# Finer layernorm chunk groups, one-group-delayed inverse square roots on VectorE, and a reordered ScalarE start in the head phase

A Trainium2 kernel in raw Bass, reviewed for correctness before it was run.

## The reference

~~~python
import numpy as np
import jax
import jax.numpy as jnp
def _softmax(x, axis=-1):
    return jax.nn.softmax(x, axis=axis)
def _gelu(x):
    return jax.nn.gelu(x, approximate=True)
def _silu(x):
    return jax.nn.silu(x)
def _sigmoid(x):
    return jax.nn.sigmoid(x)
def _layernorm(x, axis=-1, eps=1e-05):
    m = jnp.mean(x, axis=axis, keepdims=True)
    v = jnp.var(x, axis=axis, keepdims=True)
    return (x - m) / jnp.sqrt(v + eps)
def _scatter_add(tgt, idx, src, axis=0):
    return tgt.at[idx].add(src)
def _segment_sum(src, seg, n):
    return jax.ops.segment_sum(src, seg, n)
kernel_name = 'mk_recurrent_d1_jaxref_r4_e008f3'
def setup_inputs(seed: int=0):
    np.random.seed(seed)
    _w = jnp.asarray
    def _L0_attn_setup():
        import jax, jax.numpy as jnp
        import numpy as np
        D_MODEL = 256
        N_STATE = 256
        def _ssm_scan(A, B_x):
            a = jnp.broadcast_to(A, B_x.shape)
            def combine(c1, c2):
                a1, b1 = c1
                a2, b2 = c2
                return (a1 * a2, a2 * b1 + b2)
            _, h = jax.lax.associative_scan(combine, (a, B_x), axis=1)
            return h
        key = jax.random.key(seed)
        k_x, k_A, k_Bw, k_Bb, k_Cw, k_Cb = jax.random.split(key, 6)
        x = jax.random.normal(k_x, (8, 512, D_MODEL), dtype=jnp.float32)
        log_A = jax.random.normal(k_A, (N_STATE,), dtype=jnp.float32) * 0.1 - 1.0
        bnd_B = 1.0 / np.sqrt(D_MODEL)
        B_w = jax.random.uniform(k_Bw, (N_STATE, D_MODEL), minval=-bnd_B, maxval=bnd_B, dtype=jnp.float32)
        B_b = jax.random.uniform(k_Bb, (N_STATE,), minval=-bnd_B, maxval=bnd_B, dtype=jnp.float32)
        bnd_C = 1.0 / np.sqrt(N_STATE)
        C_w = jax.random.uniform(k_Cw, (D_MODEL, N_STATE), minval=-bnd_C, maxval=bnd_C, dtype=jnp.float32)
        C_b = jax.random.uniform(k_Cb, (D_MODEL,), minval=-bnd_C, maxval=bnd_C, dtype=jnp.float32)
        return {'x': x, 'log_A': log_A, 'B_w': B_w, 'B_b': B_b, 'C_w': C_w, 'C_b': C_b}
    _L0_attn_in = _L0_attn_setup()
    def _L0_ffn_setup():
        import jax, jax.numpy as jnp
        import numpy as np
        B, S, H, I, E, TOP_K = (1, 512, 256, 512, 8, 2)
        key = jax.random.key(seed)
        ks = jax.random.split(key, 6)
        x = jax.random.normal(ks[0], (B, S, H), dtype=jnp.float32)
        Wr = jax.random.normal(ks[1], (H, E), dtype=jnp.float32) * (1.0 / np.sqrt(H))
        br = jnp.zeros((E,), dtype=jnp.float32)
        W1 = jax.random.normal(ks[2], (E, H, I), dtype=jnp.float32) * (1.0 / np.sqrt(H))
        W3 = jax.random.normal(ks[3], (E, H, I), dtype=jnp.float32) * (1.0 / np.sqrt(H))
        W2 = jax.random.normal(ks[4], (E, I, H), dtype=jnp.float32) * (1.0 / np.sqrt(I))
        return {'x': x, 'Wr': Wr, 'br': br, 'W1': W1, 'W3': W3, 'W2': W2}
    _L0_ffn_in = _L0_ffn_setup()
    _d = {'L0_attn_x': _L0_attn_in['x'], 'L0_attn_log_A': _L0_attn_in['log_A'], 'L0_attn_B_w': _L0_attn_in['B_w'], 'L0_attn_B_b': _L0_attn_in['B_b'], 'L0_attn_C_w': _L0_attn_in['C_w'], 'L0_attn_C_b': _L0_attn_in['C_b'], 'L0_ffn_Wr': _L0_ffn_in['Wr'], 'L0_ffn_br': _L0_ffn_in['br'], 'L0_ffn_W1': _L0_ffn_in['W1'], 'L0_ffn_W3': _L0_ffn_in['W3'], 'L0_ffn_W2': _L0_ffn_in['W2']}
    _x0 = _d['L0_attn_x']
    _d['L0_attn_x'] = jax.random.normal(jax.random.fold_in(jax.random.key(seed), 1), (8, 1024, 256), dtype=_x0.dtype)
    del _x0
    return _d
def reference(L0_attn_x, L0_attn_log_A, L0_attn_B_w, L0_attn_B_b, L0_attn_C_w, L0_attn_C_b, L0_ffn_Wr, L0_ffn_br, L0_ffn_W1, L0_ffn_W3, L0_ffn_W2):
    def _L0_attn_ref(x, log_A, B_w, B_b, C_w, C_b):
        import jax, jax.numpy as jnp
        import numpy as np
        D_MODEL = 256
        N_STATE = 256
        def _ssm_scan(A, B_x):
            a = jnp.broadcast_to(A, B_x.shape)
            def combine(c1, c2):
                a1, b1 = c1
                a2, b2 = c2
                return (a1 * a2, a2 * b1 + b2)
            _, h = jax.lax.associative_scan(combine, (a, B_x), axis=1)
            return h
        A = jax.nn.sigmoid(log_A)
        B_x = jnp.einsum('btd,nd->btn', x, B_w) + B_b
        h = _ssm_scan(A, B_x)
        y = jnp.einsum('btn,dn->btd', h, C_w) + C_b
        return y
    def _L0_ffn_ref(x, Wr, br, W1, W3, W2):
        import jax, jax.numpy as jnp
        import numpy as np
        B, S, H, I, E, TOP_K = (1, 512, 256, 512, 8, 2)
        logits = jnp.einsum('bsh,he->bse', x, Wr) + br
        routing_weights, expert_indices = jax.lax.top_k(logits, TOP_K)
        routing_weights = jax.nn.softmax(routing_weights, axis=-1)
        c = jnp.sum(jax.nn.one_hot(expert_indices, E, dtype=x.dtype) * routing_weights[..., None], axis=-2)
        gate = jnp.einsum('bsh,ehi->besi', x, W1)
        up = jnp.einsum('bsh,ehi->besi', x, W3)
        h = jax.nn.silu(gate) * up
        y = jnp.einsum('besi,eih->besh', h, W2)
        out = jnp.einsum('bse,besh->bsh', c, y)
        return out
    x = L0_attn_x
    xn = _layernorm(x, axis=-1)
    s = _L0_attn_ref(xn, L0_attn_log_A, L0_attn_B_w, L0_attn_B_b, L0_attn_C_w, L0_attn_C_b)
    g = _silu(_L0_ffn_ref(xn, L0_ffn_Wr, L0_ffn_br, L0_ffn_W1, L0_ffn_W3, L0_ffn_W2))
    x = x + s * g
    return x
_drawn_inputs = setup_inputs
def setup_inputs(seed=0):
    import zlib
    import numpy as np
    out = dict(_drawn_inputs(seed))
    spreads = {'L0_ffn_br': (0.0, 0.293)}
    factors = {'L0_attn_log_A': 64.0, 'L0_attn_B_b': 8.0, 'L0_attn_C_b': 6.491}
    for name, (base, spread) in spreads.items():
        noise = np.random.default_rng([zlib.crc32(name.encode()), seed]).standard_normal(out[name].shape)
        drawn = base * np.exp(spread * noise) if base else spread * noise
        out[name] = jnp.asarray(drawn.astype(out[name].dtype))
    for name, factor in factors.items():
        out[name] = (out[name] * factor).astype(out[name].dtype)
    return out
~~~

## The kernel before

This version passed the check below.

Parts that the change does not touch are left out, as marked.

~~~python
from contextlib import ExitStack, contextmanager
import concourse.bass as bass
from concourse import mybir
P = 128
BATCH, SEQ, D = 8, 1024, 256
E, I = 8, 512
N_STATE = 256
EPS = 1e-5
T = BATCH * SEQ
TILES = T // P
CT = 4
CHUNKS = TILES // CT
CW = CT * P
KD = D // P
ROW = D + 2
KI = I // P
KN = N_STATE // P
TW = 2 * P
EXP_TILES = 2 * T // TW + E - 1
SLOT_TILES = EXP_TILES * TW // P
SLOTS = SLOT_TILES * P
PAIRS = 2 * TILES
W_COLS = 2 * KD * I + KI * D
W3_AT, W2_AT = KD * I, 2 * KD * I
W_PARTS = ((0, KD * I), (W3_AT, KD * I), (W2_AT, KI * D))
LO_AT = W2_AT
LN_GROUPS = ((0, 2), (2, 4), (4, 8), (8, 12), (12, 14), (14, 16))
LN_GROUP = [n for n, (a, b) in enumerate(LN_GROUPS) for c in range(a, b)]
XN_HOME = CHUNKS - 2
DVE_TILES, POOL_TILES, ACT_TILES = (0,), (1,), (2, 3)
Q = 32
LOWEST = -3.0e38
XG_RING, Y_RING, OH_RING = 4, 2, 3
CB_ROWS = (0, 32)
S_BANKS = ((0, 1), (2, 3), (4, 6), (5, 7))
ZERO_PARTS = 4
BX_BEFORE, BX_AFTER = 7, 12
BATCH_TILES = 4
BATCHES = TILES // BATCH_TILES
@contextmanager
def loop(eng, start, end, step):
    with eng.Fori(0, (end - start) // step) as n:
        yield n * step + start
def build(nc, x, log_A, B_w, B_b, C_w, C_b, Wr, br, W1, W3, W2, out):
    f32, f32r, bf16, i32 = mybir.dt.float32, mybir.dt.float32r, mybir.dt.bfloat16, mybir.dt.int32
    ALU, ACT, AX = mybir.AluOpType, mybir.ActivationFunctionType, mybir.AxisListType
    x_v = x.rearrange("b (j p) d -> p (b j) d", p=P)
    out_v = out.rearrange("b (j p) d -> p (b j) d", p=P)
    xn_rows = nc.dram_tensor("xn_rows", [T + TW, ROW], f32).ap()
    xn_v = xn_rows[0:T, 0:D].rearrange("(j p) d -> p j d", p=P)
    weights_v = xn_rows[0:T, D:ROW].rearrange("(j p) k -> p j k", p=P)
    y_rows = nc.dram_tensor("y_rows", [T + TW, D], f32).ap()
    y_v = y_rows[0:T, :].rearrange("(j p) d -> p j d", p=P)
    ctx = ExitStack()
    with ctx:
        def sb(name, shape, dt, where=ctx):
            return where.enter_context(nc.sbuf_tensor(name, shape, dt))
        def sem(name):
            return ctx.enter_context(nc.semaphore(name))
        x_sb = sb("x_sb", [P, TILES, D], f32)
        h_sb = sb("h_sb", [P, BATCH * KN * SEQ], f32)
        ident = sb("ident", [P, P], f32)
        token_idx = sb("token_idx", [P, SLOT_TILES], i32)
        choice_of = sb("choice_of", [P, SLOT_TILES], f32)
        new_expert = sb("new_expert", [P, EXP_TILES], i32)
        weights = sb("weights", [P, TILES, 2], f32)
        A_sb = sb("A_sb", [P, KN], f32)
        Bb_sb = sb("Bb_sb", [P, KN], f32)
        with ExitStack() as head:
            xnT = sb("xnT", [P, CHUNKS, KD, CW], f32, head)
            scratch = sb("scratch", [P, 2 * CT * D], f32, head)
            BwT = sb("BwT", [P, KD, N_STATE], f32, head)
            Wr_sb = sb("Wr_sb", [P, KD, E], f32, head)
            Wr_q = sb("Wr_q", [P, KD, Q], f32, head)
            stats = sb("stats", [P, 4, CT, 6], f32, head)
            meanvar = sb("meanvar", [P, CHUNKS, CT, 2], f32, head)
            rstd = sb("rstd", [P, CHUNKS, CT], f32, head)
            shift = sb("shift", [P, CHUNKS, CT], f32, head)
            br_sb = sb("br_sb", [P, E], f32, head)
            eps_sb = sb("eps_sb", [P, 1], f32, head)
            zero_bf = sb("zero_bf", [P, 2 * SLOT_TILES], bf16, head)
        with ExitStack() as mid:
            raw = sb("raw", [P, W_COLS], f32, mid)
            W_sb = sb("W_sb", [P, 2 * W_COLS], f32r, mid)
            xg = sb("xg", [P, XG_RING, 2, ROW], f32, mid)
            xh = sb("xh", [P, KD * TW], f32r, mid)
            xl = sb("xl", [P, KD * TW], f32r, mid)
            hbuf = sb("hbuf", [P, KI * TW], f32, mid)
            hh = sb("hh", [P, 2, KI * TW], f32r, mid)
            hl = sb("hl", [P, 2, KI * TW], f32r, mid)
            y_sb = sb("y_sb", [P, Y_RING, 2, D], f32, mid)
            y_low = sb("y_low", [P, 2, D], f32, mid)
            w_slot = sb("w_slot", [P, SLOT_TILES], f32, mid)
        with ExitStack() as tail:
            Cw_raw = sb("Cw_raw", [P, KD, N_STATE], f32, tail)
            Cb_raw = sb("Cb_raw", [P, D], f32, tail)
            CwT = sb("CwT", [P, KN * D], f32, tail)
            Cb_rows = sb("Cb_rows", [P, 2 * D], f32r, tail)
# ... lines 99 to 115 left out
        Bw_raw = xnT[:, CHUNKS - 1, 0, :].rearrange("p (k d) -> p k d", k=KN)
        root, newton = xnT[:, CHUNKS - 1, 1, 0:TILES], xnT[:, CHUNKS - 1, 1, TILES:3 * TILES]
        before = late(P)
        ones = late(P)
# ... lines 120 to 147 left out
        bank = [ctx.enter_context(nc.psum_tensor(f"bank{n}", [P, 512], f32)) for n in range(8)]
# ... lines 149 to 159 left out
        BwT_psum, BwT_ready = sem("BwT_psum"), sem("BwT_ready")
        stats_ready, meanvar_ready, root_ready, rstd_ready = sem("stats_ready"), sem("meanvar_ready"), sem("root_ready"), sem("rstd_ready")
        xn_dve_ready, xn_pool_ready, xn_act_ready = sem("xn_dve_ready"), sem("xn_pool_ready"), sem("xn_act_ready")
        xnT_psum, xnT_ready, router_done = sem("xnT_psum"), sem("xnT_ready"), sem("router_done")
        Wr_ready, logitsT_ready, logits_psum = sem("Wr_ready"), sem("logitsT_ready"), sem("logits_psum")
# ... lines 165 to 205 left out
        def _(eng):
            def wait_xn(c):
                eng.wait_ge(xn_dve_ready, c + 1)
                eng.wait_ge(xn_pool_ready, c + 1)
                eng.wait_ge(xn_act_ready, c + 1)
# ... lines 211 to 213 left out
                wait_xn(c)
                eng.dma_start(xn_v[:, c * CT:(c + 1) * CT, :], xn_of(c)).then_inc(xn_stored[c // 2], 16)
            W_v = (W1.rearrange("e (k p) i -> p e k i", p=P), W3.rearrange("e (k p) i -> p e k i", p=P),
                   W2.rearrange("e (k p) d -> p e k d", p=P))
            def zero_rows():
                eng.wait_ge(zeros_ready, 1)
                for n in range(ZERO_PARTS):
                    j = TILES // ZERO_PARTS
                    eng.dma_start(y_v[:, n * j:(n + 1) * j, :], zeros[:, 0:D].unsqueeze(1).broadcast_to([P, j, D])).then_inc(rows_zeroed, 16)
                for rows in (xn_rows, y_rows):
                    cols = rows.shape[1]
                    eng.dma_start(rows[T:T + TW, :].rearrange("(t p) d -> p t d", p=P),
                                  zeros[:, 0:cols].unsqueeze(1).broadcast_to([P, 2, cols])).then_inc(rows_zeroed, 16)
            eng.wait_ge(bx_psum, 2 * 2)
            for e in range(E):
                for n, (at, cols) in enumerate(W_PARTS):
                    if e:
                        eng.wait_ge(w_low[n], e)
                    elif n == 2:
                        zero_rows()
                        eng.wait_ge(rows_zeroed, 16 * (ZERO_PARTS + 2))
                    k = W_v[n].shape[2]
                    eng.dma_start(raw[:, at:at + cols].rearrange("p (k i) -> p k i", k=k), W_v[n][:, e, :, :]).then_inc(raw_loaded[n], 16)
            for n in range(3):
                eng.wait_ge(w_low[n], E)
            eng.dma_start(Cw_raw[:, :, :], C_w.rearrange("(k p) n -> p k n", p=P)).then_inc(c_loaded, 16)
            for row in CB_ROWS:
                eng.dma_start(Cb_raw[row:row + 1, :], C_b.rearrange("(a n) -> a n", a=1)).then_inc(c_loaded, 16)
            eng.wait_ge(tile_done, EXP_TILES)
            for q in range(Y_RING):
                eng.wait_ge(y_stored[q], 32 * len(range(q, EXP_TILES, Y_RING)))
            for c in range(CHUNKS):
                eng.dma_start(yy[:, c, :].rearrange("p (t d) -> p t d", t=CT), y_v[:, c * CT:(c + 1) * CT, :]).then_inc(y_loaded[c], 16)
            for c in range(CHUNKS - 1):
                eng.wait_ge(out_ready, 2 * c + 2)
                eng.dma_start(out_v[:, c * CT:(c + 1) * CT, :], x_sb[:, c * CT:(c + 1) * CT, :]).then_inc(out_stored, 16)
            for n in range(2):
                at = (CHUNKS - 1) * CT + n * CT // 2
                eng.wait_ge(out_ready, 2 * CHUNKS - 1 + n)
                eng.dma_start(out_v[:, at:at + CT // 2, :], x_sb[:, at:at + CT // 2, :]).then_inc(out_stored, 16)
            eng.wait_ge(out_stored, 16 * (CHUNKS + 1))
        @block.gpsimd
        def _(eng):
            done = [0]
            def link(ins):
                done[0] += 1
                ins.then_inc(pool_step, 1)
                eng.wait_ge(pool_step, done[0])
            for m in (ident, before, edge_step):
                eng.memset(m[:, :], 0.0 if m is ident else 1.0).then_inc(pool_step, 1)
            eng.memset(ones, 1.0)
            eng.memset(eps_sb[:, :], EPS)
            eng.memset(zero_bf[:, :], 0.0)
            eng.memset(Wr_q[:, :, :], 0.0)
            eng.iota(iota_two, [[1, SLOT_TILES], [0, 2]], base=0, channel_multiplier=0, allow_small_or_imprecise_dtypes=True)
            eng.iota(iota_f, [[1, SLOT_TILES]], base=0, channel_multiplier=0, allow_small_or_imprecise_dtypes=True)
            eng.iota(token_val, [[0, 1]], base=1, channel_multiplier=1, allow_small_or_imprecise_dtypes=True)
            eng.iota(rank_desc, [[-1, E]], base=E, channel_multiplier=0, allow_small_or_imprecise_dtypes=True)
            done[0] += 3
            eng.wait_ge(pool_step, done[0])
            eng.affine_select(out=ident[:, :], in_=ident[:, :], compare_op=ALU.not_equal, fill=1.0, base=0,
                              pattern=[[-1, P]], channel_multiplier=1)
            eng.affine_select(out=edge_step, in_=edge_step, compare_op=ALU.is_gt, fill=1.0 - TILES, base=P - E,
                              pattern=[[0, 1]], channel_multiplier=-1)
            eng.affine_select(out=before, in_=before, compare_op=ALU.is_gt, fill=0.0, base=0,
                              pattern=[[1, P]], channel_multiplier=-1).then_inc(consts_ready, 1)
            for c in range(CHUNKS):
                wait_apart(eng, rstd_ready, LN_GROUP[c] + 1)
                for t in POOL_TILES:
                    last = eng.tensor_scalar(xn_of(c)[:, t, :], x_sb[:, c * CT + t, :], meanvar[:, c, t, 0:1], rstd[:, c, t:t + 1],
                                             ALU.subtract, ALU.mult)
                last.then_inc(xn_pool_ready, 1)
            eng.wait_ge(bx_psum, 2 * 3)
            eng.memset(zeros, 0.0).then_inc(zeros_ready, 1)
            eng.wait_ge(slots_ready, 1)
            eng.wait_ge(edges_psum, 1)
            tile_no = iota_f[:, 0:EXP_TILES]
            link(eng.tensor_scalar(pool_t, tile_no, starts[:, 1:2], None, ALU.is_equal))
            for e in range(2, E):
                link(eng.tensor_scalar(pool_u, tile_no, starts[:, e:e + 1], float(e), ALU.is_equal, ALU.mult))
                link(eng.tensor_tensor(pool_t, pool_t, pool_u, ALU.add))
            eng.tensor_copy(new_expert[:, :], pool_t).then_inc(tiles_ready, 1)
            eng.wait_ge(cum_psum, 1)
            link(eng.iota(trash, [[0, EXP_TILES], [P, 2]], base=T, channel_multiplier=1, allow_small_or_imprecise_dtypes=True))
            wait_apart(eng, cum_ready, 1)
            link(eng.tensor_scalar(token_step, cum, float(P), -1.0, ALU.mult, ALU.add))
            eng.tensor_tensor(token_step, token_step, trash, ALU.subtract).then_inc(token_step_ready, 1)
            def gather(i):
                for t in range(2):
                    eng.indirect_dma_start(out=xg[:, i % XG_RING, t, :], out_offset=None, in_=xn_rows,
                                           in_offset=bass.IndirectOffsetOnAxis(ap=token_idx[:, 2 * i + t:2 * i + t + 1], axis=0))\
                       .then_inc(xg_loaded[i % XG_RING], 16)
            def scatter(i):
                wait_apart(eng, y_ready, i + 1)
                if i:
                    eng.wait_ge(y_stored[(i - 1) % Y_RING], 32 * ((i - 1) // Y_RING + 1))
                for t in range(2):
                    eng.indirect_dma_start(out=y_rows,
                                           out_offset=bass.IndirectOffsetOnAxis(ap=token_idx[:, 2 * i + t:2 * i + t + 1], axis=0),
                                           in_=y_sb[:, i % Y_RING, t, :], in_offset=None, bounds_check=T + TW - 1, oob_is_err=True,
                                           compute_op=ALU.add)\
                       .then_inc(y_stored[i % Y_RING], 16)
            eng.wait_ge(tables_ready, 1)
            for b in range(BATCH):
                eng.wait_ge(xn_stored[b], 32)
            eng.wait_ge(rows_zeroed, 16 * (ZERO_PARTS + 2))
            eng.wait_ge(bx_psum, 2 * BX_AFTER)
            eng.wait_ge(w_stored, 16)
            for i in range(XG_RING):
                gather(i)
            for i in range(EXP_TILES):
                if i + XG_RING < EXP_TILES:
                    wait_apart(eng, slot_weighed, i + 1)
                    gather(i + XG_RING)
                scatter(i)
        @block.scalar
        def _(eng):
            eng.dma_start(Bw_raw, B_w.rearrange("(k p) d -> p k d", p=P)).then_inc(bw_loaded, 16)
            eng.dma_start(Wr_sb[:, :, :], Wr.rearrange("(k p) e -> p k e", p=P)).then_inc(small_loaded, 16)
            eng.dma_start(A_sb[:, :], log_A.rearrange("(m p) -> p m", p=P), allow_slow_non_contiguous=True).then_inc(small_loaded, 16)
            eng.dma_start(Bb_sb[:, :], B_b.rearrange("(m p) -> p m", p=P), allow_slow_non_contiguous=True).then_inc(small_loaded, 16)
            eng.dma_start(br_sb[:, :], br.rearrange("(a e) -> a e", a=1).broadcast_to([P, E])).then_inc(small_loaded, 16)
            def keep_xnT(c):
                eng.wait_ge(xnT_psum, c + 1)
                for k in range(KD):
                    last = eng.activation(xnT[:, c, k, :], bank[c % 2 * 2 + k][:, :], ACT.Copy)
                last.then_inc(xnT_ready, 1)
            def keep_logits(g):
                eng.wait_ge(router_done, g + 1)
                if g >= 2:
                    eng.wait_ge(logits_psum, g - 1)
                eng.activation(logitsT[:, g % 2 * CW:(g % 2 + 1) * CW], ps_logitsT[:, :], ACT.Copy).then_inc(logitsT_ready, 1)
            def take_root(n):
                a, b = LN_GROUPS[n]
                eng.wait_ge(meanvar_ready, n + 1)
                eng.activation(root[:, a * CT:b * CT].rearrange("p (c t) -> p c t", t=CT), meanvar[:, a:b, :, 1], ACT.Sqrt,
                               bias=eps_sb[:, :]).then_inc(root_ready, 1)
            def scale_xn(c):
                eng.wait_ge(rstd_ready, LN_GROUP[c] + 1)
                for t in ACT_TILES:
                    last = eng.activation(xn_of(c)[:, t, :], x_sb[:, c * CT + t, :], ACT.Identity,
                                          scale=rstd[:, c, t:t + 1], bias=shift[:, c, t:t + 1])
                last.then_inc(xn_act_ready, 1)
            eng.wait_ge(consts_ready, 1)
            take_root(0)
            eng.wait_ge(BwT_psum, 1)
            eng.activation(BwT[:, :, :], bank[5][:, :].rearrange("p (k n) -> p k n", k=KD), ACT.Copy).then_inc(BwT_ready, 1)
            eng.wait_ge(small_loaded, 64)
            eng.activation(Wr_q[:, :, 0:E], Wr_sb[:, :, :], ACT.Copy).then_inc(Wr_ready, 1)
            for c in range(CHUNKS):
                scale_xn(c)
                if c:
                    keep_xnT(c - 1)
                if c + 1 < CHUNKS and LN_GROUP[c + 1] > LN_GROUP[c]:
                    take_root(LN_GROUP[c + 1])
                if c >= 7 and c % 4 == 3:
                    keep_logits(c // 4 - 1)
            keep_xnT(CHUNKS - 1)
            keep_logits(CHUNKS // 4 - 1)
            def keep_bx(c0, q, m):
                eng.wait_ge(bx_psum, 2 * (c0 + q) + m + 1)
                if q == m == 0 and c0 < XN_HOME:
                    eng.wait_ge(xn_stored[c0 // 2], 32)
                eng.activation(h_half(c0, q)[:, m, :], bank[2 * q + m][:, :], ACT.Identity,
                               bias=Bb_sb[:, m:m + 1]).then_inc(bx_ready, 1)
            for c in range(BX_BEFORE):
                if c == 2:
                    eng.wait_ge(top2_ready, 1)
                    eng.activation(weights[:, :, 1], m2, ACT.Exp).then_inc(ratio_ready, 1)
                if c == 3:
                    eng.activation(A_sb[:, :], A_sb[:, :], ACT.Sigmoid).then_inc(A_ready, 1)
                    eng.wait_ge(weights_ready, 1)
                    eng.dma_start(weights_v, weights[:, :, :], allow_slow_non_contiguous=True).then_inc(w_stored, 16)
                for m in range(KN):
                    keep_bx(c // 2 * 2, c % 2, m)
            for c in range(BX_BEFORE, BX_AFTER):
                for m in range(KN):
                    keep_bx(c // 2 * 2, c % 2, m)
            def high(n):
                eng.activation(w_part(n, 0), raw_part(n), ACT.Copy).then_inc(w_high[n], 1)
            def next_expert(i):
                return eng.value_load(new_expert[0:1, bass.ds(i, 1)], min_val=0, max_val=E - 1)
            def high_if(e, n):
                with eng.If(e > 0):
                    eng.wait_ge(raw_loaded[n], e * 16 + 16)
                    high(n)
            eng.wait_ge(table_psum, 1)
            for n in range(3):
                eng.wait_ge(raw_loaded[n], 16)
                high(n)
            for c in range(BX_AFTER, CHUNKS):
                if c == CHUNKS - 2:
                    eng.wait_ge(tables_ready, 1)
                    eng.wait_ge(tiles_ready, 1)
                for m in range(KN):
                    keep_bx(c // 2 * 2, c % 2, m)
            def x_high(i):
                eng.wait_ge(xT_psum, i + 1)
                eng.activation(xh[:, :], ps_xT[:, :], ACT.Copy).then_inc(xh_ready, 1)
            def silu(i, n):
                if not isinstance(i, int) or i:
                    eng.wait_ge(hl_ready, 2 * i + (n - 1))
                eng.wait_ge(gate_psum, 2 * i + (n + 1))
                eng.activation(hbuf[:, n * 512:(n + 1) * 512], ps_gate[n][:, :], ACT.Silu).then_inc(silu_ready, 1)
            def h_high(i, r, n):
                eng.wait_ge(h_ready, 2 * i + (n + 1))
                eng.activation(hh[:, r, n * 512:(n + 1) * 512], hbuf[:, n * 512:(n + 1) * 512], ACT.Copy).then_inc(hh_ready, 1)
            def keep_y_low(i):
                eng.wait_ge(slot_weighed, i + 1)
                for t in range(2):
                    eng.activation(y_low[:, t, :], ps_y[t][:, D:2 * D], ACT.Identity, scale=w_slot[:, bass.ds(2 * i + t, 1)]).then_inc(y_low_ready, 1)
            def keep_C():
                eng.wait_ge(c_loaded, 48)
                eng.activation(Cb_hi[CB_ROWS[1]:CB_ROWS[1] + 1, :], Cb_raw[CB_ROWS[1]:CB_ROWS[1] + 1, :], ACT.Copy).then_inc(Cb_hi_ready, 1)
                eng.wait_ge(rows_cleared, 1)
                for n in range(2):
                    eng.activation(Cb_rows[0:1, n * D:(n + 1) * D], Cb_raw[0:1, :], ACT.Copy).then_inc(Cb_ready, 1)
                eng.wait_ge(CwT_psum, 1)
                eng.activation(CwT[:, :], bank[6][:, :], ACT.Copy).then_inc(CwT_ready, 1)
            def expert_step(i, r, y=True, gate=True, xT=True):
                if y:
                    e = next_expert(i)
                if xT:
                    e_next = next_expert(i + 2)
                if y:
                    eng.wait_ge(tile_done, i)
                    keep_y_low(i - 1)
                    high_if(e, 2)
                if not gate:
                    keep_C()
                    return
                for n in range(2):
                    silu(i + 1, n)
                if xT:
                    high_if(e_next, 0)
                h_high(i + 1, 1 - r, 0)
                if xT:
                    x_high(i + 2)
                    high_if(e_next, 1)
                h_high(i + 1, 1 - r, 1)
            x_high(0)
            expert_step(-1, 1, y=False)
            expert_step(0, 0, y=False)
            for i in range(1, 3):
                expert_step(i, i % 2)
            with loop(eng, 3, EXP_TILES - 2, 2) as i0:
                for n in range(2):
                    expert_step(i0 + n, (n + 1) % 2)
            last = EXP_TILES - 1
            expert_step(last - 1, 1, xT=False)
            expert_step(last, 0, gate=False, xT=False)
            eng.wait_ge(tile_done, EXP_TILES)
            keep_y_low(last)
            for c in range(CHUNKS):
                eng.wait_ge(y_loaded[c], 16)
                eng.activation(yy[:, c, :], yy[:, c, :], ACT.Silu).then_inc(g_ready, 1)
        @block.vector
        def _(eng):
            done = [0]
            def link(ins, between=lambda: None):
                done[0] += 1
                ins.then_inc(dve_step, 1)
                between()
                eng.wait_ge(dve_step, done[0])
            def moments(c, between):
                eng.wait_ge(x_loaded[c], 16)
                for t in range(CT):
                    last = eng.bn_stats(stats[:, c % 4, t, :], x_sb[:, c * CT + t, :])
                last.then_inc(stats_ready, 1)
                between()
                wait_apart(eng, stats_ready, c + 1)
                for t in range(CT):
                    last = eng.bn_aggr(meanvar[:, c, t, :], stats[:, c % 4, t, :])
                return last
            def invert_root(n, a, b, between):
                mean, var = meanvar[:, a:b, :, 0], meanvar[:, a:b, :, 1]
                r0, t0, t1 = (v[:, at + a * CT:at + b * CT].rearrange("p (c t) -> p c t", t=CT)
                              for v, at in ((root, 0), (newton, 0), (newton, TILES)))
                r = rstd[:, a:b, :]
                eng.wait_ge(root_ready, n + 1)
                link(eng.reciprocal(r0, r0), between)
                link(eng.scalar_tensor_tensor(out=t0, in0=var, scalar=EPS, in1=r0, op0=ALU.add, op1=ALU.mult), between)
                link(eng.scalar_tensor_tensor(out=t1, in0=t0, scalar=-0.5, in1=r0, op0=ALU.mult, op1=ALU.mult), between)
                link(eng.scalar_tensor_tensor(out=r, in0=t1, scalar=1.5, in1=r0, op0=ALU.add, op1=ALU.mult), between)
                eng.scalar_tensor_tensor(out=shift[:, a:b, :], in0=mean, scalar=-1.0, in1=r, op0=ALU.mult, op1=ALU.mult).then_inc(rstd_ready, 1)
            scaled, can_scale = [0], [0]
            def scale_one():
                if scaled[0] < can_scale[0]:
                    c = scaled[0]
                    for t in DVE_TILES:
                        last = eng.tensor_scalar(xn_of(c)[:, t, :], x_sb[:, c * CT + t, :], meanvar[:, c, t, 0:1], rstd[:, c, t:t + 1],
                                                 ALU.subtract, ALU.mult)
                    last.then_inc(xn_dve_ready, 1)
                    scaled[0] += 1
            for n, (a, b) in enumerate(LN_GROUPS):
                for c in range(a, b):
                    last = moments(c, scale_one)
                last.then_inc(meanvar_ready, 1)
                scale_one()
                invert_root(n, a, b, scale_one)
                wait_apart(eng, rstd_ready, n + 1)
                can_scale[0] = b
            while scaled[0] < CHUNKS:
                scale_one()
            def tiles(v):
                return v.rearrange("p (j e) -> p j e", e=E)
            def per_tile(v):
                return v.unsqueeze(2).broadcast_to([P, TILES, E])
            def per_expert(v):
                return v.unsqueeze(1).broadcast_to([P, TILES, E])
            T0, T1, T2, T3 = (tiles(v) for v in tab)
            eng.wait_ge(xn_stored[BATCH - 1], 32)
            eng.wait_ge(xnT_psum, CHUNKS)
            br_tiles = br_sb[:, :].unsqueeze(1).broadcast_to([P, CT * 4, E]).rearrange("p (c t) e -> p c t e", c=4)
            for g in range(CHUNKS // 4):
                eng.wait_ge(logits_psum, g + 1)
                last = eng.tensor_tensor(T0[:, g * 4 * CT:(g + 1) * 4 * CT, :].rearrange("p (c t) e -> p c t e", c=4),
                                         ps_logits[g][:, :].rearrange("p (t c q) -> p c t q", t=CT, c=4)[:, :, :, 0:E],
                                         br_tiles, ALU.add)
            link(last)
            for top, choice, left in ((m1, T1, T0), (m2, T2, T2)):
                if top is m2:
                    link(eng.scalar_tensor_tensor(out=T2, in0=T1, scalar=LOWEST, in1=T0, op0=ALU.mult, op1=ALU.add))
                link(eng.tensor_reduce(top, left, AX.X, ALU.max))
                link(eng.tensor_tensor(choice, left, per_tile(top), ALU.is_equal))
                link(eng.tensor_tensor(choice, choice, per_expert(rank_desc), ALU.mult))
                link(eng.tensor_reduce(key, choice, AX.X, ALU.max))
                link(eng.tensor_tensor(choice, per_tile(key), per_expert(rank_desc), ALU.is_equal))
            link(eng.tensor_tensor(T3, T1, T2, ALU.add))
            eng.tensor_tensor(m2, m2, m1, ALU.subtract).then_inc(top2_ready, 1)
            w1, w2 = weights[:, :, 0], weights[:, :, 1]
            eng.wait_ge(ratio_ready, 1)
            link(eng.tensor_scalar(w1, w2, 1.0, None, ALU.add))
            link(eng.reciprocal(w1, w1))
            link(eng.tensor_tensor(w2, w2, w1, ALU.mult))
            eng.tensor_tensor(w2, w2, w1, ALU.subtract).then_inc(weights_ready, 1)
            eng.wait_ge(rank_psum, 1)
            counts = tiles(ps_count[:, :])
            for e in range(E):
                last = eng.tensor_tensor_scan(T0[:, :, e], ones[:, 0:TILES], counts[:, :, e], 0.0, ALU.mult, ALU.add)
            link(last)
            link(eng.tensor_tensor(T3, T0, counts, ALU.subtract))
            eng.tensor_tensor(T3, T3, tiles(ps_rank[:, :]), ALU.add)
            link(eng.tensor_scalar(total_i, T0[:, TILES - 1, :], TW - 1.0, float(TW), ALU.add, ALU.max))
            link(eng.tensor_single_scalar(total_i, total_i, TW.bit_length() - 1, ALU.logical_shift_right))
            link(eng.tensor_copy(tiles_of, total_i))
            link(eng.tensor_tensor_scan(ends, ones[:, 0:E], tiles_of, 0.0, ALU.mult, ALU.add))
            link(eng.tensor_tensor(starts, ends, tiles_of, ALU.subtract))
            link(eng.tensor_scalar(base, starts, float(TW), None, ALU.mult))
            eng.tensor_tensor(T3, T3, per_expert(base), ALU.add)
            link(eng.tensor_tensor(T0, T0, per_expert(base), ALU.add))
            eng.tensor_tensor(T1, T1, T3, ALU.mult).then_inc(slots_ready, 1)
            link(eng.tensor_tensor(T2, T2, T3, ALU.mult))
            by_choice = slot.rearrange("p (j k) -> p j k", k=2)
            eng.tensor_reduce(by_choice[:, :, 0], T1, AX.X, ALU.add)
            link(eng.tensor_reduce(by_choice[:, :, 1], T2, AX.X, ALU.add))
            def halves(value, value_i, part, lo, hi):
                link(eng.tensor_copy(value_i, value))
                link(eng.tensor_single_scalar(part, value_i, P - 1, ALU.bitwise_and))
                link(eng.tensor_copy(lo, part))
                link(eng.tensor_single_scalar(part, value_i, 7, ALU.logical_shift_right))
                link(eng.tensor_copy(hi, part))
            halves(slot, slot_i, part_i, slot_lo, slot_hi)
            eng.wait_ge(edges_psum, 1)
            link(eng.tensor_copy(edge, ps_edges[:, :].rearrange("p (g c) -> p g c", g=4)[:, :, 0]))
            halves(edge, edge_i, edge_part, edge_lo, edge_hi)
            def one_hots(out, index, tiles, cols):
                iota = iota_two[:, 0:2 * cols].rearrange("p (c k) -> p c k", k=2).unsqueeze(1).broadcast_to([P, tiles, cols, 2])
                two = index.rearrange("p (n k) -> p n k", k=2).unsqueeze(2).broadcast_to([P, tiles, cols, 2])
                return eng.tensor_tensor(out, iota, two, ALU.is_equal)
# ... lines 584 to 640 left out
            def add_y(i, r, stored):
                for t in range(2):
                    eng.wait_ge(y_low_ready, 2 * i + (t + 1))
                    if stored is not None and t == 0:
                        eng.wait_ge(y_stored[r], stored)
                    last = eng.scalar_tensor_tensor(out=y_sb[:, r, t, :], in0=ps_y[t][:, 0:D], scalar=w_slot[:, bass.ds(2 * i + t, 1)],
                                                    in1=y_low[:, t, :], op0=ALU.mult, op1=ALU.add)
                last.then_inc(y_ready, 1)
            def expert_step(i, n, stored=None, w2=True, gate=True, xT=True):
                r = n % 2
                if w2:
                    add_y(i - 1, 1 - r, stored)
                    low_if(next_expert(i), 2)
                if not gate:
                    return
                if xT:
# ... lines 657 to 710 left out
            def apply(c):
                eng.wait_ge(g_ready, c + 1)
                for n, b in enumerate(S_BANKS[c % len(S_BANKS)]):
                    two = yy[:, c, n * 512:(n + 1) * 512]
                    eng.wait_ge(s_psum, 2 * c + n + 1)
# ... lines 716 to 728 left out
        def _(eng):
# ... lines 730 to 735 left out
            def transpose_xn(c):
                eng.wait_ge(xn_dve_ready, c + 1)
                eng.wait_ge(xn_pool_ready, c + 1)
                eng.wait_ge(xn_act_ready, c + 1)
# ... lines 740 to 760 left out
            for c in range(CHUNKS):
                transpose_xn(c)
                if c == 5:
                    eng.wait_ge(Wr_ready, 1)
                    eng.wait_ge(BwT_ready, 1)
                if c >= 5 and c % 4 == 1:
                    router(c // 4 - 1)
                if c >= 9 and c % 4 == 1:
                    transpose_logits(c // 4 - 2)
            transpose_logits(CHUNKS // 4 - 2)
# ... lines 771 to 839 left out
            def gate(i, first=False):
                if not first:
                    eng.wait_ge(silu_ready, 2 * i)
                eng.wait_ge(xl_ready, i + 1)
                product(ps_gate, 0, gate_psum)
            def up(i, first=False):
                if not first:
                    eng.wait_ge(h_ready, 2 * i)
                    eng.wait_ge(hl_ready, 2 * i)
                product(ps_up, W3_AT, up_psum)
            def down(i, r, first=False, last=False):
# ... lines 851 to 853 left out
                else:
                    eng.wait_ge(h_ready, 2 * i + 3)
                if not first:
                    eng.wait_ge(y_ready, i)
                for t in range(2):
# ... lines 859 to 894 left out
            def states_out(c):
                h_g = h_half(c // 2 * 2, c % 2)
                for n, b in enumerate(S_BANKS[c % len(S_BANKS)]):
                    if c >= len(S_BANKS):
                        eng.wait_ge(u_ready, 2 * (c - len(S_BANKS)) + n + 1)
                    eng.matmul(bank[b][:, :], pick[:, :], Cb_rows[:, :], start=True, stop=False)
                    for t in range(2 * n, 2 * n + 2):
                        o = bank[b][:, (t % 2) * D:(t % 2 + 1) * D]
                        for m in range(KN):
                            last = eng.matmul(o, h_g[:, m, t * P:(t + 1) * P], CwT[:, m * D:(m + 1) * D],
                                              start=False, stop=t % 2 == 1 and m == KN - 1)
                    last.then_inc(s_psum, 1)
            for c in range(CHUNKS):
# ... lines 908 to 910 left out
_INS = ["L0_attn_x", "L0_attn_log_A", "L0_attn_B_w", "L0_attn_B_b", "L0_attn_C_w", "L0_attn_C_b",
        "L0_ffn_Wr", "L0_ffn_br", "L0_ffn_W1", "L0_ffn_W3", "L0_ffn_W2"]
def kernel(**inputs):
# ... lines 914 to 918 left out
    for name in _INS:
        a = np.ascontiguousarray(inputs[name])
        arrays[name] = a
        args.append(nc.dram_tensor(name, a.shape, mybir.dt.from_np(a.dtype), kind="ExternalInput").ap())
    out = nc.dram_tensor("out", [BATCH, SEQ, D], mybir.dt.float32, kind="ExternalOutput").ap()
# ... lines 924 to 926 left out
~~~

## The change

The head phase should start earlier: the first two chunks become layernorm groups of their own and the rest go in pairs, so the first normalised rows reach the transposes sooner. VectorE finishes a group's `rstd` after the first chunk of the next group's moments, which gives ScalarE time to take the root. ScalarE runs a one-column `Sqrt` early to bring in the activation table, then scales chunk 0 before it handles `BwT` and `Wr_q`. VectorE's and GpSimd's tile shares become tables indexed by chunk parity, with the same split as before.

~~~diff
--- before.py
+++ after.py
@@ -23,12 +23,12 @@
 W_COLS = 2 * KD * I + KI * D
 W3_AT, W2_AT = KD * I, 2 * KD * I
 W_PARTS = ((0, KD * I), (W3_AT, KD * I), (W2_AT, KI * D))
 LO_AT = W2_AT
-LN_GROUPS = ((0, 2), (2, 4), (4, 8), (8, 12), (12, 14), (14, 16))
+LN_GROUPS = ((0, 1), (1, 2)) + tuple((c, c + 2) for c in range(2, CHUNKS, 2))
 LN_GROUP = [n for n, (a, b) in enumerate(LN_GROUPS) for c in range(a, b)]
 XN_HOME = CHUNKS - 2
-DVE_TILES, POOL_TILES, ACT_TILES = (0,), (1,), (2, 3)
+DVE_TILES, POOL_TILES, ACT_TILES = ((0,), (0,)), ((1,), (1,)), (2, 3)
 Q = 32
 LOWEST = -3.0e38
 XG_RING, Y_RING, OH_RING = 4, 2, 3
 CB_ROWS = (0, 32)
@@ -278,9 +278,9 @@
             eng.affine_select(out=before, in_=before, compare_op=ALU.is_gt, fill=0.0, base=0,
                               pattern=[[1, P]], channel_multiplier=-1).then_inc(consts_ready, 1)
             for c in range(CHUNKS):
                 wait_apart(eng, rstd_ready, LN_GROUP[c] + 1)
-                for t in POOL_TILES:
+                for t in POOL_TILES[c % 2]:
                     last = eng.tensor_scalar(xn_of(c)[:, t, :], x_sb[:, c * CT + t, :], meanvar[:, c, t, 0:1], rstd[:, c, t:t + 1],
                                              ALU.subtract, ALU.mult)
                 last.then_inc(xn_pool_ready, 1)
             eng.wait_ge(bx_psum, 2 * 3)
@@ -354,19 +354,22 @@
                     last = eng.activation(xn_of(c)[:, t, :], x_sb[:, c * CT + t, :], ACT.Identity,
                                           scale=rstd[:, c, t:t + 1], bias=shift[:, c, t:t + 1])
                 last.then_inc(xn_act_ready, 1)
             eng.wait_ge(consts_ready, 1)
+            eng.activation(root[:, 0:1], eps_sb[:, :], ACT.Sqrt)
             take_root(0)
+            scale_xn(0)
+            take_root(1)
             eng.wait_ge(BwT_psum, 1)
             eng.activation(BwT[:, :, :], bank[5][:, :].rearrange("p (k n) -> p k n", k=KD), ACT.Copy).then_inc(BwT_ready, 1)
             eng.wait_ge(small_loaded, 64)
             eng.activation(Wr_q[:, :, 0:E], Wr_sb[:, :, :], ACT.Copy).then_inc(Wr_ready, 1)
-            for c in range(CHUNKS):
+            for c in range(1, CHUNKS):
                 scale_xn(c)
-                if c:
-                    keep_xnT(c - 1)
-                if c + 1 < CHUNKS and LN_GROUP[c + 1] > LN_GROUP[c]:
-                    take_root(LN_GROUP[c + 1])
+                keep_xnT(c - 1)
+                n = LN_GROUP[c]
+                if c == LN_GROUPS[n][0] and n + 1 < len(LN_GROUPS):
+                    take_root(n + 1)
                 if c >= 7 and c % 4 == 3:
                     keep_logits(c // 4 - 1)
             keep_xnT(CHUNKS - 1)
             keep_logits(CHUNKS // 4 - 1)
@@ -497,23 +500,33 @@
                 link(eng.scalar_tensor_tensor(out=r, in0=t1, scalar=1.5, in1=r0, op0=ALU.add, op1=ALU.mult), between)
                 eng.scalar_tensor_tensor(out=shift[:, a:b, :], in0=mean, scalar=-1.0, in1=r, op0=ALU.mult, op1=ALU.mult).then_inc(rstd_ready, 1)
             scaled, can_scale = [0], [0]
             def scale_one():
+                while scaled[0] < can_scale[0] and not DVE_TILES[scaled[0] % 2]:
+                    scaled[0] += 1
                 if scaled[0] < can_scale[0]:
                     c = scaled[0]
-                    for t in DVE_TILES:
+                    for t in DVE_TILES[c % 2]:
                         last = eng.tensor_scalar(xn_of(c)[:, t, :], x_sb[:, c * CT + t, :], meanvar[:, c, t, 0:1], rstd[:, c, t:t + 1],
                                                  ALU.subtract, ALU.mult)
-                    last.then_inc(xn_dve_ready, 1)
+                    if DVE_TILES[c % 2]:
+                        last.then_inc(xn_dve_ready, 1)
                     scaled[0] += 1
+            def finish_group(n):
+                invert_root(n, *LN_GROUPS[n], scale_one)
+                wait_apart(eng, rstd_ready, n + 1)
+                can_scale[0] = LN_GROUPS[n][1]
             for n, (a, b) in enumerate(LN_GROUPS):
                 for c in range(a, b):
                     last = moments(c, scale_one)
-                last.then_inc(meanvar_ready, 1)
+                    if c == b - 1:
+                        last.then_inc(meanvar_ready, 1)
+                    if c == a and n >= 2:
+                        finish_group(n - 1)
+                if n == 0:
+                    finish_group(0)
                 scale_one()
-                invert_root(n, a, b, scale_one)
-                wait_apart(eng, rstd_ready, n + 1)
-                can_scale[0] = b
+            finish_group(len(LN_GROUPS) - 1)
             while scaled[0] < CHUNKS:
                 scale_one()
             def tiles(v):
                 return v.rearrange("p (j e) -> p j e", e=E)
~~~

## The check

The check is the build for the chip, then a run in the instruction-level simulator with its race detector on. The run must end, and the outputs must be finite and agree with the reference within bounds. The ways it can end:

A. it passes
B. a data race: two accesses to the same memory (SBUF, PSUM or DRAM) that nothing orders, a PSUM bank conflict among them
C. a semaphore race: a wait that different increments can meet, or an increment or clear that is not ordered with a wait and can change what the wait sees
D. deadlock or hang: instructions wait on each other for ever, whether the build finds the cycle, the simulator stops, or the run times out
E. NaN or inf turns up in an output or on the way
F. wrong values: finite, but they differ from the reference by more than the check allows
G. a read of memory that was never written or still holds another tile's data, or an access out of bounds
H. the build refuses the kernel: no space, an operand or instruction that the hardware rules do not allow, or a check of the builder such as low-precision accumulation
I. the chip stops the program with an error

## The review, before the run

**Group tables.** `CHUNKS` is 16, so `LN_GROUPS` is (0,1), (1,2), (2,4), …, (14,16). That is nine groups covering each chunk once. `LN_GROUP` gives 0, 1, 2, 2, 3, 3, …, 8, 8. Both parities still give tile 0 to VectorE, tile 1 to GpSimd and tiles 2 and 3 to ScalarE, so all four tiles are written and the three `xn_*_ready` semaphores still count one per chunk.

**VectorE counts.**
- `meanvar_ready` rises only at `c == b - 1`, nine times.
- `finish_group(0)` runs after group 0. Groups 1 to 7 finish at the first chunk of the next group. `finish_group(len(LN_GROUPS) - 1)` closes group 8.
- `rstd_ready` therefore reaches 9, in order. The final `while scaled[0] < CHUNKS` ends because `can_scale` is then 16.

**ScalarE counts.** `take_root(0)` and `take_root(1)` stand before the loop. Inside it, c=1 takes root 2, c=2 takes 3, c=4 takes 4, and so on to c=12, which takes 8. At c=14 the bound `n + 1 < len(LN_GROUPS)` stops it. `scale_xn` runs for 0 and then 1 to 15, so `xn_act_ready` reaches 16.

**Deadlock.**
- `finish_group(1)` at c=2 needs root 1, which needs `rstd_ready` 1 and `meanvar_ready` 2. Both are already given.
- `finish_group(2)` at c=4 needs root 2. ScalarE reaches it after `scale_xn(1)` (`rstd_ready` 2) and `keep_xnT(0)`.
- Steady state: `take_root(4)` follows `keep_xnT(3)`, which needs `xn_dve_ready` 4. VectorE scales chunk 2 inside `moments(5, scale_one)` and chunk 3 at the end of that group. It asks for root 4 only at c=8.
- Tail: root 8 follows `keep_xnT(11)`. Chunk 11 is scaled at the end of group 7, before `finish_group(8)` waits.
- The `BwT_psum` wait now comes after `scale_xn(0)`. The old order shows that PE produces `BwT` without chunk 0's ScalarE share, so no cycle appears.

**Same-engine reads on VectorE.** The Trainium skill's VectorE page says the DRAIN does not make a same-engine read after a write safe. `moments` still waits on `stats_ready`. `invert_root` reads `meanvar` after `root_ready`, which follows that group's `meanvar_ready`. Its chain is linked, and `wait_apart(eng, rstd_ready, n + 1)` precedes the larger `can_scale`. The four-slot `stats` ring has later `stats_ready` waits between an aggregate and the reuse of its slot.

**Buffers.** `root` and `newton` are sliced per group and stay disjoint, so root n can be written while group n-1 is inverted. They share `xnT[:, CHUNKS - 1, 1, :]`, which `keep_xnT(15)` overwrites only after `xnT_psum` 16. That count follows `xn_dve_ready` 16 and hence the last inversion. `Bw_raw` uses the other half, index 0. The first groups give [P,1,4] views, which match on both sides of each instruction.

**Least trusted place.** `eng.activation(root[:, 0:1], eps_sb[:, :], ACT.Sqrt)` writes a column that `take_root(0)` then writes as part of columns 0 to 3. Nothing signals the first write's completion, and the `meanvar_ready` wait between them does not depend on it.
- This is write after write on one in-order engine, with no read of the early value. VectorE's read waits on `root_ready`, raised by the second write, so the final value is right.
- The input is ordered by `consts_ready`, raised after the `eps_sb` memset on the same GpSimd queue.
- A detector that demands a semaphore even for same-engine overwrites would report it. PE already writes one bank repeatedly without waits in `states_out`, which is weak evidence against that, since accumulation may be a special case.

**Numerics.** The formulas are unchanged, and the preload value is the finite root of 1e-5. Sizes and PSUM banks are unchanged.

Chances: A 71%, B 19%, C 2%, D 4%, E 1%, F 1%, G 1%, H 1%, I 0%.
Forecast: A

## The result

The version failed with a data race.

~~~text
RaceCondition: Single-core race (core 0)
WRITE(xnT) without proper synchronization with prior op WRITE(xnT) which is Activation instruction #6, but this WRITE is only synchronized with Activation instructions through #0.
Prior Instruction I-1572 : ACT Activation wait:S[consts_ready]>=1 out=[dt.float32@xnT_set+15872:[[16384, 128], [1, 1]]] in=[dt.float32@eps_sb_set:[[1, 128], [1, 1]], 0, 1, 0] func=ActivationFunctionType.Sqrt 
Current Instruction I-1574 : ACT Activation wait:S[meanvar_ready]>=1 out=[dt.float32@xnT_set+15872:[[16384, 128], [1, 4]]] in=[dt.float32@meanvar_set+1:[[128, 128], [2, 4]], dt.float32@eps_sb_set:[[1, 128], [1, 1]], 1, 0] func=ActivationFunctionType.Sqrt  update:S[root_ready]++1
~~~

## The repair

A later version passed the same check. Against the failing version:

~~~diff
--- before.py
+++ after.py
@@ -349,19 +349,19 @@
                 eng.activation(root[:, a * CT:b * CT].rearrange("p (c t) -> p c t", t=CT), meanvar[:, a:b, :, 1], ACT.Sqrt,
                                bias=eps_sb[:, :]).then_inc(root_ready, 1)
             def scale_xn(c):
                 eng.wait_ge(rstd_ready, LN_GROUP[c] + 1)
                 for t in ACT_TILES:
                     last = eng.activation(xn_of(c)[:, t, :], x_sb[:, c * CT + t, :], ACT.Identity,
                                           scale=rstd[:, c, t:t + 1], bias=shift[:, c, t:t + 1])
                 last.then_inc(xn_act_ready, 1)
             eng.wait_ge(consts_ready, 1)
-            eng.activation(root[:, 0:1], eps_sb[:, :], ACT.Sqrt)
+            eng.activation(shift[:, CHUNKS - 1, CT - 1:CT], eps_sb[:, :], ACT.Sqrt)
             take_root(0)
             scale_xn(0)
             take_root(1)
             eng.wait_ge(BwT_psum, 1)
             eng.activation(BwT[:, :, :], bank[5][:, :].rearrange("p (k n) -> p k n", k=KD), ACT.Copy).then_inc(BwT_ready, 1)
             eng.wait_ge(small_loaded, 64)
             eng.activation(Wr_q[:, :, 0:E], Wr_sb[:, :, :], ACT.Copy).then_inc(Wr_ready, 1)
             for c in range(1, CHUNKS):
                 scale_xn(c)
~~~

## Why

The fault is one added line on ScalarE together with the call after it:

`eng.activation(root[:, 0:1], eps_sb[:, :], ACT.Sqrt)`
`take_root(0)`

The first line is there to run a `Sqrt` early, and it writes its result into column 0 of `root`. With group 0 now chunk 0 alone, `take_root(0)` writes `root[:, a * CT:b * CT]`, which is columns 0 to 3. The two writes overlap in column 0.

The tool's operands match. `xnT` is [128, 16, 2, 512], so one partition row holds 16384 elements, and `root` starts at 15 × 1024 + 512 = 15872. The prior write is `xnT_set+15872` with one column. The current write has the same start and four columns, reads `meanvar` from offset 1 at step 2, and increments `root_ready`.

Nothing orders the two writes. The preload has no `then_inc`, and nothing waits for it. The only wait between them is `meanvar_ready` >= 1. VectorE raises that after the moments of chunk 0, and up to then it has waited on nothing that follows the preload. The tool says so: the second write is "only synchronized with Activation instructions through #0", while the preload is #6. Program order on one engine did not count as ordering. In the version before, `root` got one ScalarE write per group, each to its own columns, until `keep_xnT(15)` overwrote it behind `xnT_psum`, so no such unordered pair existed.

The repair changes one line. The preload now writes `shift[:, CHUNKS - 1, CT - 1:CT]`, column 63 of `shift`.

- The next writer of that column is VectorE, in `invert_root` for group 8, which writes `shift[:, 14:16, :]`.
- That call first runs `eng.wait_ge(root_ready, n + 1)` with a target of 9. All nine increments sit on `take_root` activations issued after the preload on ScalarE.
- The only reader is `scale_xn(15)`, which waits for `rstd_ready` 9. It therefore reads VectorE's value and never the dummy.

The detector does credit an unsignalled compute instruction once a later compute instruction's increment on that engine has been waited for. The passing version relies on this: the unlinked `eng.tensor_tensor(T3, T3, tiles(ps_rank[:, :]), ALU.add)` is followed by linked instructions before `T3` is used again.

So the repair removes the unordered pair and does not hide it. The dummy's destination now meets its next writer only across a semaphore that a later ScalarE instruction raised. The repaired version passed, and the printed repair touches no other line. The new `LN_GROUPS`, the parity tables, `finish_group`, the reordered `scale_xn(0)` and `take_root(1)`, and the moved `BwT_psum` wait therefore have nothing to do with this failure.

Keeping `root` as the destination and adding an increment to the preload plus a wait before `take_root(0)` should also order the pair (not run).

The evidence does not settle how the tool numbers ScalarE instructions, or what its "#0" is.

## On a chip

Harm looks unlikely but is not excluded by anything shown: the Trainium skill's PSUM page calls ScalarE's queue strict FIFO, while its ScalarE activation page says back-to-back ACTIVATEs overlap by about 93 ns, and no page measures two overlapping ScalarE writes with no wait between them. If the dummy did land after `take_root(0)`'s write and before VectorE's read, by the code column 0 would hold the root of 1e-5, about 0.0032, and `rstd` for the first tile would be badly wrong.

## The review in hindsight

The review singled out the right line as its least trusted place and noted that nothing signals the first write's completion and that the `meanvar_ready` wait does not depend on it. It then chose A, leaving B at 19%.

The step that went wrong was resting the forecast on "This is write after write on one in-order engine, with no read of the early value." The sentence is true, but it asked whether the final value would be right, where the check asks whether something orders the two accesses. Issue order on one engine was taken as the likelier ordering, although the review had named the detector that would refuse it.

The code hinted the other way. VectorE uses `link` and `wait_apart` between its own dependent instructions, and GpSimd waits on `pool_step` between its memsets and the selects over the same buffers; these waits guard reads as well as overwrites. On ScalarE, reused buffers such as `logitsT` and `hbuf` are overwritten only after a wait on their consumer, `logits_psum` or `hl_ready`. The preload's destination had no wait of that kind.

The counterexample, matmuls in `states_out`, came from another engine and from accumulation. The review itself called it weak, yet it was the only evidence offered about what the detector lets pass. The counts and the deadlock trace held: the repaired version keeps those lines and passed.

## What to carry to other kernels

When a dummy or warm-up instruction is added, treat its destination as a real write: list the next writer and reader of those bytes and name the semaphore that orders each. Two overlapping ScalarE writes were a race to this detector with no wait covering the first, even though the early value was never read. Check whether the destination's next access comes after a wait on the dummy's own increment or, as this detector accepted for the repair's `shift` column, on the increment of a later compute instruction on the same engine.
